# Recommender forward pass: embedding lookups, pairwise dot interactions, three-layer MLP

A Trainium2 kernel in raw Bass, and a series of changes to it. Each change is traced through the code, then its result is given.

The kernel looks up 27 embedding fields for 512 samples, forms their pairwise dot products and feeds them, with dense features, to a three-layer MLP. Large tables are gathered by indirect DMAs and transposed on PE; eight small tables, one of them for the second half of the batch only, are multiplied by one-hot matrices. ACT copies each small table to `top`, the DVE puts the remainder in `low` and compares ids into the ring `hot`, and PE accumulates both products in PSUM. PE and ACT walk the stage list `ORDER_OF_STAGES`, and the DVE walks it with its lookup compares one unit ahead. Counting semaphores order the reuse of SBUF slots and PSUM banks between engines.

## The inputs

The reference program's inputs, by name, type and shape:

~~~text
dense_ctx: float32 [512, 16]
ids: int32 [512, 27]
tbl_0: float32 [1000, 128]
tbl_1: float32 [125000, 128]
tbl_2: float32 [1250, 128]
tbl_3: float32 [1250, 128]
tbl_4: float32 [1250, 128]
tbl_5: float32 [12500, 128]
tbl_6: float32 [1000, 128]
tbl_7: float32 [1000, 128]
tbl_8: float32 [12500, 128]
tbl_9: float32 [12500, 128]
tbl_10: float32 [1000, 128]
tbl_11: float32 [12500, 128]
tbl_12: float32 [12500, 128]
tbl_13: float32 [1000, 128]
tbl_14: float32 [1000, 128]
tbl_15: float32 [12500, 128]
tbl_16: float32 [1250, 128]
tbl_17: float32 [1000, 128]
tbl_18: float32 [1250, 128]
tbl_19: float32 [12500, 128]
tbl_20: float32 [1250, 128]
tbl_21: float32 [12500, 128]
tbl_22: float32 [1250, 128]
tbl_23: float32 [1250, 128]
tbl_24: float32 [1250, 128]
tbl_25: float32 [1250, 128]
tbl_26: float32 [1250, 128]
W_top1: float32 [367, 512]
b_top1: float32 [512]
W_top2: float32 [512, 256]
b_top2: float32 [256]
W_top3: float32 [256, 1]
~~~

## The kernel

This version passes the check below.

~~~python
import concourse.bass as bass
from concourse import mybir
from contextlib import ExitStack
VOCAB = [1000, 125000, 1250, 1250, 1250, 12500, 1000, 1000, 12500, 12500, 1000, 12500, 12500, 1000, 1000,
         12500, 1250, 1000, 1250, 12500, 1250, 12500, 1250, 1250, 1250, 1250, 1250]
NF = len(VOCAB)
P = 128
BATCH = 512
BT = BATCH // P
FP = 32
S = 4
NG = P // S
JQ = 3
NC = NF // JQ
IN = NF - 1
WIDE = (S - 1) * FP + IN
NI = [min(JQ * (c + 1) - 1, IN) for c in range(NC)]
ROW0 = [sum(NI[:c]) for c in range(NC + 1)]
ZR = ROW0[NC]
DENSE = 16
DENSE_PRODUCTS = ((0, 0), (0, 1), (1, 0), (1, 1), (0, 2), (2, 0))
H1, H2 = 512, 256
M1, M2 = H1 // P, H2 // P
KP = 125
SMALL = [f for f in range(NF) if VOCAB[f] == 1000]
LARGER = [f for f in range(NF) if VOCAB[f] == 1250][:1]
ONEHOT = SMALL + LARGER
KT = [VOCAB[f] // KP for f in ONEHOT]
NO, NO0 = len(ONEHOT), len(SMALL)
TILE0 = [sum(KT[:t]) if t < NO0 else 2 * KT[0] * (t - NO0) for t in range(NO)]
GATHER = [f for f in range(NF) if f not in ONEHOT]
ORDER = GATHER + ONEHOT[::-1]
NGA = [NF - NO0, NF - NO]
CH = 4
CHUNKS = [[list(range(a, min(a + CH, NGA[b // 2]))) for a in range(0, NGA[b // 2], CH)] for b in range(BT)]
CHUNKS[-1][-1:] = [CHUNKS[-1][-1][:-1], CHUNKS[-1][-1][-1:]]
CHUNK0 = [sum(len(CHUNKS[a]) for a in range(b)) for b in range(BT + 1)]
UNITS = [(0, t) for t in range(NO0)] + [(1, t) for t in range(NO)]
HALF = BATCH // 2
KG = 2
GROUP0 = [sum(KT[t] // KG for _, t in UNITS[:u]) for u in range(len(UNITS) + 1)]
RING = 5
WARM = 13
AHEAD = 2
SPLIT_AT = [t - AHEAD if t < NO0 else NO0 + 2 * (t - NO0) + 4 for t in range(NO)]
ROWS = 6
RAW = 3
SETS = 8
SQ = NG // SETS
EARLY = 1
ALTERNATE = NO0 + EARLY
FILL = {
    0: dict(first=(1, 1, 0), second=(1, 1, 0), layer1=(1, 1, 0), layer2=(1, 2, 0), layer3=(0, 0, 1)),
    1: dict(first=(1, 1, 0), second=(1, 1, 0), layer1=(1, 1, 0), layer2=(0, 2, 0), layer3=(0, 0, 1)),
    2: dict(first=(0, 2, 0), second=(0, 1, 0), layer1=(0, 1, 0), layer2=(0, 2, 0), layer3=(0, 0, 1)),
    3: dict(first=(0, 0, 0), second=(0, 0, 0), layer1=(0, 0, 0), layer2=(0, 0, 0), layer3=(0, 0, 0)),
}
def order():
    units = [("look_up", u, 0) for u in range(len(UNITS))]
    chunks = [[("rows", b, c) for c in range(len(CHUNKS[b]))] for b in range(BT)] + [[]]
    def take(queue, n):
        taken = queue[:n]
        del queue[:n]
        return taken
    out = take(units, 2)
    while len(units) > NO:
        out += take(units, 1) + take(chunks[0], 1)
    for _ in range(EARLY):
        out += take(units, 1) + take(chunks[0], 1)
    out += chunks[0]
    sets = [[("dots", b, h) for h in range(SETS)] for b in range(BT)] + [[]]
    for b in range(BT):
        out += sets[b]
        for stage in ("first", "second", "layer1", "layer2", "layer3"):
            n_units, n_chunks, n_sets = FILL[b][stage]
            out += take(units, n_units) + take(chunks[b + 1], n_chunks) + take(sets[b + 1], n_sets)
            out.append((stage, b, 0))
        if b == 1:
            out += units
        out += chunks[b + 1]
    return out
ORDER_OF_STAGES = order()
def count_before(kind, stage):
    return sum(x[0] == kind for x in ORDER_OF_STAGES[:ORDER_OF_STAGES.index(stage)])
def compare_ahead(stages):
    units = [x for x in stages if x[0] == "look_up"]
    out = [units[0]]
    for x in stages:
        if x[0] != "look_up":
            out.append(x)
        elif x != units[-1]:
            out.append(units[units.index(x) + 1])
    return out
def tower(nc, tables, gather_ids, onehot_ids, minus_first_rows, identity, dense_t, w_dense, w1, b1, w2, b2, w3, y):
    fp32, fp32r, fp16, i32 = mybir.dt.float32, mybir.dt.float32r, mybir.dt.float16, mybir.dt.int32
    bf16 = mybir.dt.bfloat16
    ALU = mybir.AluOpType
    ACT = mybir.ActivationFunctionType
    with ExitStack() as ctx:
        def sb(name, shape, dt):
            return ctx.enter_context(nc.sbuf_tensor(name, shape, dt))
        def sem(name):
            return ctx.enter_context(nc.semaphore(name))
        ids_sb = sb("ids_sb", [P, BT, NF], i32)
        ident = sb("ident", [P, P], fp32)
        minus_row0 = sb("minus_row0", [P, 2], fp32)
        scratch = sb("scratch", [P, 1], bf16)
        warm = sb("warm", [P, BATCH], bf16)
        w1_sb = sb("w1_sb", [ZR, JQ, H1], fp32)
        parts = sb("parts", [2 * DENSE, 3, BATCH], bf16)
        denseK = sb("denseK", [len(DENSE_PRODUCTS) * DENSE, BATCH], bf16)
        w_denseK = sb("w_denseK", [len(DENSE_PRODUCTS) * DENSE, H1], bf16)
        b1_sb = sb("b1_sb", [P, M1], fp32)
        w2_sb = sb("w2_sb", [P, M1, H2], fp32)
        b2_sb = sb("b2_sb", [P, M2], fp32)
        w3_sb = sb("w3_sb", [P, M2], fp32)
        rows = sb("rows", [P, ROWS, CH, P], fp32)
        rowsT = sb("rowsT", [P, BATCH, FP], fp32)
        raw = sb("raw", [KP, RAW, max(KT) * P], fp32)
        top = sb("top", [KP, sum(KT[:NO0]), P], fp32r)
        low = sb("low", [KP, sum(KT[:NO0]), P], fp32r)
        raw_ids = sb("raw_ids", [P, RAW, BATCH], i32)
        ids_wide = sb("ids_wide", [KP, NO, BATCH], fp16)
        hot = sb("hot", [KP, RING, KG, HALF], fp32r)
        dots = sb("dots", [WIDE, 2, NF, NG], fp32)
        dotsQ = sb("dotsQ", [JQ * NG, S, ZR], fp32)
        dotsT = sb("dotsT", [ZR, JQ, BATCH], fp32)
        dense = dotsT[0:2 * DENSE, 0, :]
        rest = dotsT[0:2 * DENSE, 1, :]
        h1 = sb("h1", [P, M1, P], fp32)
        h2 = sb("h2", [P, M2, P], fp32)
        y_sb = sb("y_sb", [1, BATCH], fp32)
        ps = ctx.enter_context(nc.psum_tensor("ps", [P, 8, 512], fp32))
        TR = [0, 1]
        DOT = [4, 5]
        Z0, Z1 = 2, 3
        Q0, Q1 = 6, 7
        FIRST = [(Q0, (0, 1, 2)), (Q1, (3, 4)), (Z0, (5, 6)), (Z1, (7, 8))]
        HID = [Z0, Z1, Q0, Q1]
        def acc(u):
            return ps[:, DOT[0] if u >= ALTERNATE else Q1 if u % 2 else Z1, 0:HALF]
        ids_in = sem("ids_in")
        ident_in = sem("ident_in")
        row0_in = sem("row0_in")
        raw_ids_in = [sem(f"raw_ids_in{t}") for t in range(NO)]
        mlp_in = sem("mlp_in")
        dense_in = sem("dense_in")
        parts_ready = sem("parts_ready")
        denseK_in = sem("denseK_in")
        raw_in = [sem(f"raw_in{t}") for t in range(NO)]
        rows_in = [[sem(f"rows_in{b}_{c}") for c in range(len(CHUNKS[b]))] for b in range(BT)]
        warm_ready = sem("warm_ready")
        pads_zero = sem("pads_zero")
        ids_stored = sem("ids_stored")
        top_ready = sem("top_ready")
        low_ready = sem("low_ready")
        hot_ready = sem("hot_ready")
        hot_used = sem("hot_used")
        acc_stored = sem("acc_stored")
        tr_ready = sem("tr_ready")
        tr_stored = sem("tr_stored")
        dots_ready = sem("dots_ready")
        dots_dve_stored = sem("dots_dve_stored")
        dots_act_stored = sem("dots_act_stored")
        q_ready = sem("q_ready")
        q_dve_stored = sem("q_dve_stored")
        q_act_stored = sem("q_act_stored")
        z_ready = sem("z_ready")
        z_dve_stored = sem("z_dve_stored")
        z_act_stored = sem("z_act_stored")
        h1_ready = sem("h1_ready")
        h1_dve_stored = sem("h1_dve_stored")
        h1_act_stored = sem("h1_act_stored")
        h2_ready = sem("h2_ready")
        h2_dve_stored = sem("h2_dve_stored")
        h2_act_stored = sem("h2_act_stored")
        y_ready = sem("y_ready")
        y_stored = sem("y_stored")
        y_out = sem("y_out")
        block = ctx.enter_context(nc.Block())
        @block.sync
        def _(sp):
            def load_ids(t):
                sp.dma_start(raw_ids[:, t % RAW, :], onehot_ids[t:t + 1, :].broadcast_to([P, BATCH])).then_inc(raw_ids_in[t], 16)
            def load_table(t):
                src = tables[ONEHOT[t]].rearrange("(p k) d -> p (k d)", k=KT[t])
                for a, b in ((0, 120), (120, KP)):
                    sp.dma_start(raw[a:b, t % RAW, 0:KT[t] * P], src[a:b, :]).then_inc(raw_in[t], 16)
            sp.dma_start(ids_sb[:], gather_ids).then_inc(ids_in, 16)
            sp.dma_start(minus_row0[:], minus_first_rows).then_inc(row0_in, 16)
            load_table(0)
            for t in range(1, NO0):
                if t >= RAW:
                    sp.wait_ge(ids_stored, t - RAW + 1)
                load_ids(t)
                if t >= RAW:
                    sp.wait_ge(low_ready, t - RAW + 1)
                load_table(t)
                if t == 1:
                    sp.dma_start(ident[:], identity).then_inc(ident_in, 16)
            sp.dma_start(dotsT[0:DENSE, 0, :], dense_t).then_inc(dense_in, 16)
            sp.dma_start(dotsT[DENSE:2 * DENSE, 0, :], w_dense).then_inc(dense_in, 16)
            sp.wait_ge(acc_stored, NO0)
            for q in range(JQ):
                sp.dma_start(w1_sb[:, q, :], w1[:, q, :]).then_inc(mlp_in, 16)
            for dst, src in ((b1_sb[:], b1), (w2_sb[:], w2), (b2_sb[:], b2), (w3_sb[:], w3)):
                sp.dma_start(dst, src).then_inc(mlp_in, 16)
            sp.wait_ge(parts_ready, 4)
            for n, (a, b) in enumerate(DENSE_PRODUCTS):
                rows_n = slice(n * DENSE, (n + 1) * DENSE)
                sp.dma_start(denseK[rows_n, :], parts[0:DENSE, a, :]).then_inc(denseK_in, 16)
                sp.dma_start(w_denseK[rows_n, :], parts[DENSE:2 * DENSE, b, :]).then_inc(denseK_in, 16)
            for t in range(NO0, NO):
                sp.wait_ge(ids_stored, t - RAW + 1)
                load_ids(t)
                sp.wait_ge(low_ready, t - RAW + 1)
                load_table(t)
            sp.wait_ge(y_stored, BT)
            sp.dma_start(y, y_sb[:]).then_inc(y_out, 16)
            sp.wait_ge(y_out, 16)
        @block.gpsimd
        def _(pool):
            pool.wait_ge(ids_in, 16)
            for b in range(BT):
                for c, chunk in enumerate(CHUNKS[b]):
                    i = CHUNK0[b] + c
                    if i >= ROWS:
                        pool.wait_ge(tr_ready, i - ROWS + 1)
                    for k, n in enumerate(chunk):
                        f = ORDER[n]
                        nc.gpsimd.indirect_dma_start(
                            out=rows[:, i % ROWS, k, :], out_offset=None, in_=tables[f],
                            in_offset=bass.IndirectOffsetOnAxis(ap=ids_sb[:, b, f:f + 1], axis=0),
                        ).then_inc(rows_in[b][c], 16)
        @block.tensor
        def _(pe):
            def keep_warm(n):
                for _ in range(n):
                    nc.tensor.matmul(ps[:, DOT[0], :], warm[:, 0:P], warm[:], start=True, stop=True)
            def look_up(u):
                half, t = UNITS[u]
                if half == 0 or t >= NO0:
                    pe.wait_ge(top_ready, t + 1)
                    pe.wait_ge(low_ready, t + 1)
                if u < ALTERNATE:
                    if u >= 2:
                        pe.wait_ge(acc_stored, u - 1)
                else:
                    if u > ALTERNATE:
                        pe.wait_ge(acc_stored, u)
                    sets = count_before("dots", ("look_up", u, 0))
                    if sets:
                        pe.wait_ge(dots_dve_stored, (sets - 1) // 2 * 2 + 1)
                        pe.wait_ge(dots_act_stored, (sets - 1) // 2 * 2 + 1)
                for k in range(KT[t]):
                    i, n = GROUP0[u] + k // KG, k % KG
                    if n == 0:
                        pe.wait_ge(hot_ready, i + 1)
                    hot_k = hot[:, i % RING, n, :]
                    nc.tensor.matmul(acc(u), top[:, TILE0[t] + k, :], hot_k, start=(k == 0), stop=False)
                    last = nc.tensor.matmul(acc(u), low[:, TILE0[t] + k, :], hot_k, start=False,
                                            stop=(k == KT[t] - 1))
                    if n == KG - 1:
                        last.then_inc(hot_used, 1)
            def transpose_rows(b, c):
                i = CHUNK0[b] + c
                if i == 0:
                    pe.wait_ge(ident_in, 16)
                pe.wait_ge(rows_in[b][c], 16 * len(CHUNKS[b][c]))
                if i >= 2:
                    pe.wait_ge(tr_stored, i - 1)
                for n in range(len(CHUNKS[b][c])):
                    last = nc.tensor.transpose(ps[:, TR[i % 2], n * P:(n + 1) * P], rows[:, i % ROWS, n, :], ident[:])
                last.then_inc(tr_ready, 1)
            def multiply_rows(b, h):
                i = b * SETS + h
                if h == 0:
                    pe.wait_ge(pads_zero, b // 2 + 1)
                    pe.wait_ge(tr_stored, CHUNK0[b + 1])
                if h == 0:
                    pe.wait_ge(acc_stored, len(UNITS) if b >= 2 else NO0)
                units = count_before("look_up", ("dots", b, h))
                if i % 2 == 0 and units > ALTERNATE:
                    pe.wait_ge(acc_stored, units)
                if i >= 2:
                    pe.wait_ge(dots_dve_stored, i - 1)
                    pe.wait_ge(dots_act_stored, i - 1)
                for g in range(SQ):
                    at = b * P + (h * SQ + g) * S
                    four = rowsT[:, at:at + S, :]
                    out = ps[0:WIDE, DOT[i % 2], g * S * NF:(g + 1) * S * NF].rearrange("p (s j) -> p s j", s=S)
                    last = nc.tensor.matmul(out, four.rearrange("p s f -> p (s f)")[:, 0:WIDE], four[:, :, 0:NF],
                                            start=True, stop=True)
                last.then_inc(dots_ready, 1)
            def first_transposes(b):
                pe.wait_ge(dots_dve_stored, (b + 1) * SETS)
                pe.wait_ge(dots_act_stored, (b + 1) * SETS)
                if b:
                    pe.wait_ge(y_stored, b)
                for bank, sets in FIRST:
                    for n, c in enumerate(sets):
                        last = nc.tensor.transpose(ps[0:JQ * NG, bank, n * P:n * P + WIDE],
                                                   dots[:, b % 2, c * JQ:(c + 1) * JQ, :].rearrange("p q g -> p (q g)"),
                                                   ident[0:WIDE, 0:WIDE])
                    last.then_inc(q_ready, 1)
            def second_transposes(b):
                pe.wait_ge(q_dve_stored, b + 1)
                pe.wait_ge(q_act_stored, b + 1)
                for bank, pair in ((Q0, (0, 1)), (Q1, (2, 3))):
                    for n, s in enumerate(pair):
                        last = nc.tensor.transpose(ps[0:ZR, bank, n * JQ * NG:(n + 1) * JQ * NG], dotsQ[:, s, :], ident[0:JQ * NG, 0:JQ * NG])
                    last.then_inc(z_ready, 1)
            def layer1(b):
                if b == 0:
                    pe.wait_ge(mlp_in, (JQ + 4) * 16)
                for m in range(M1):
                    for q in range(JQ):
                        if m == 0:
                            pe.wait_ge(z_dve_stored, JQ * b + q + 1)
                            pe.wait_ge(z_act_stored, JQ * b + q + 1)
                        nc.tensor.matmul(ps[:, HID[m], 0:P], w1_sb[:, q, m * P:(m + 1) * P],
                                         dotsT[:, q, b * P:(b + 1) * P], start=(q == 0), stop=False)
                    if b == 0 and m == 0:
                        pe.wait_ge(denseK_in, 2 * len(DENSE_PRODUCTS) * 16)
                    last = nc.tensor.matmul(ps[:, HID[m], 0:P], w_denseK[:, m * P:(m + 1) * P],
                                            denseK[:, b * P:(b + 1) * P], start=False, stop=True)
                    last.then_inc(h1_ready, 1)
            def layer2(b):
                seen = 0
                for m, k in ((0, 0), (0, 1), (0, 2), (1, 0), (0, 3), (1, 1), (1, 2), (1, 3)):
                    if k == seen:
                        pe.wait_ge((h1_dve_stored, h1_act_stored)[k % 2], 2 * b + k // 2 + 1)
                        seen += 1
                    last = nc.tensor.matmul(ps[:, HID[m], 0:P], w2_sb[:, k, m * P:(m + 1) * P],
                                            h1[:, k, :], start=(k == 0), stop=(k == M1 - 1))
                    if k == M1 - 1:
                        last.then_inc(h2_ready, 1)
            def layer3(b):
                for k in range(M2):
                    pe.wait_ge((h2_dve_stored, h2_act_stored)[k], b + 1)
                    last = nc.tensor.matmul(ps[0:1, Q0, 0:P], w3_sb[:, k:k + 1], h2[:, k, :],
                                            start=(k == 0), stop=(k == M2 - 1))
                last.then_inc(y_ready, 1)
            pe.wait_ge(warm_ready, 1)
            keep_warm(WARM)
            for stage, b, n in ORDER_OF_STAGES:
                if stage == "look_up":
                    look_up(b)
                elif stage == "rows":
                    transpose_rows(b, n)
                elif stage == "dots":
                    multiply_rows(b, n)
                elif stage == "first":
                    first_transposes(b)
                elif stage == "second":
                    second_transposes(b)
                elif stage == "layer1":
                    layer1(b)
                elif stage == "layer2":
                    layer2(b)
                else:
                    layer3(b)
        def store_dots(copy, b, h, lanes):
            for s in lanes:
                part = slice(s * FP, min((s + 1) * FP, WIDE))
                src = ps[part, DOT[(b * SETS + h) % 2], 0:SQ * S * NF].rearrange(
                    "p (g s j) -> p j g s", g=SQ, s=S)[:, :, :, s]
                last = copy(dots[part, b % 2, :, h * SQ:(h + 1) * SQ], src)
            return last
        def store_first(wait, copy, b, places):
            for place in places:
                bank, sets = FIRST[place]
                wait(q_ready, len(FIRST) * b + place + 1)
                for n, c in enumerate(sets):
                    src = ps[0:JQ * NG, bank, n * P:(n + 1) * P].rearrange("p (s i) -> p s i", s=S)
                    last = copy(dotsQ[:, :, ROW0[c]:ROW0[c + 1]], src[:, :, 0:NI[c]])
            return last
        def store_second(copy, b, pair, q):
            src = ps[0:ZR, (Q0, Q1)[pair], 0:2 * JQ * NG].rearrange("p (s q g) -> p q s g", s=2, q=JQ)
            dst = dotsT[0:ZR, :, b * P + pair * 2 * NG:b * P + (pair + 1) * 2 * NG]
            return copy(dst.rearrange("p q (s g) -> p q s g", s=2)[:, q], src[:, q])
        @block.scalar
        def _(act):
            def take_top(t):
                act.wait_ge(raw_in[t], 32)
                if t >= NO0:
                    act.wait_ge(hot_used, GROUP0[NO0 + 2 * (t - NO0) + 2])
                nc.scalar.copy(top[:, TILE0[t]:TILE0[t] + KT[t], :].rearrange("p k d -> p (k d)"),
                               raw[:, t % RAW, 0:KT[t] * P]).then_inc(top_ready, 1)
            def store_ids(t):
                act.wait_ge(raw_ids_in[t], 16)
                nc.scalar.activation(ids_wide[:, t, :], raw_ids[0:KP, t % RAW, :], ACT.Identity,
                                     bias=minus_row0[0:KP, t // NO0:t // NO0 + 1]).then_inc(ids_stored, 1)
            def look_up(u):
                half, t = UNITS[u]
                for t_next in range(AHEAD, NO):
                    if SPLIT_AT[t_next] == u:
                        store_ids(t_next)
                        take_top(t_next)
                act.wait_ge(hot_used, GROUP0[u + 1])
                nc.scalar.copy(rowsT[:, half * HALF:(half + 1) * HALF, NF - 1 - t], acc(u)).then_inc(acc_stored, 1)
            def store_rows(b, c):
                i = CHUNK0[b] + c
                act.wait_ge(tr_ready, i + 1)
                n, w = CHUNKS[b][c][0], len(CHUNKS[b][c])
                src = ps[:, TR[i % 2], 0:w * P].rearrange("p (f s) -> p s f", f=w)
                nc.scalar.copy(rowsT[:, b * P:(b + 1) * P, n:n + w], src).then_inc(tr_stored, 1)
            act.dma_start(raw_ids[:, 0, :], onehot_ids[0:1, :].broadcast_to([P, BATCH])).then_inc(raw_ids_in[0], 16)
            act.wait_ge(warm_ready, 1)
            nc.scalar.activation(scratch[:], warm[:, 0:1], ACT.Identity)
            act.wait_ge(row0_in, 16)
            for t in range(AHEAD):
                store_ids(t)
                take_top(t)
            for stage, b, n in ORDER_OF_STAGES:
                if stage == "look_up":
                    look_up(b)
                elif stage == "rows":
                    store_rows(b, n)
                elif stage == "dots":
                    act.wait_ge(dots_ready, b * SETS + n + 1)
                    store_dots(nc.scalar.copy, b, n, (2, 3)).then_inc(dots_act_stored, 1)
                elif stage == "first":
                    store_first(act.wait_ge, nc.scalar.copy, b, (1, 3)).then_inc(q_act_stored, 1)
                elif stage == "second":
                    act.wait_ge(z_ready, 2 * b + 2)
                    for q in range(JQ):
                        store_second(nc.scalar.copy, b, 1, q).then_inc(z_act_stored, 1)
                elif stage == "layer1":
                    for m in (1, 3):
                        act.wait_ge(h1_ready, M1 * b + m + 1)
                        nc.scalar.activation(h1[:, m, :], ps[:, HID[m], 0:P],
                                             ACT.Relu, bias=b1_sb[:, m:m + 1]).then_inc(h1_act_stored, 1)
                elif stage == "layer2":
                    act.wait_ge(h2_ready, M2 * b + 2)
                    nc.scalar.activation(h2[:, 1, :], ps[:, HID[1], 0:P],
                                         ACT.Relu, bias=b2_sb[:, 1:2]).then_inc(h2_act_stored, 1)
        @block.vector
        def _(dve):
            def take_low(t):
                dve.wait_ge(top_ready, t + 1)
                tiles = slice(TILE0[t], TILE0[t] + KT[t])
                nc.vector.tensor_tensor(low[:, tiles, :].rearrange("p k d -> p (k d)"), raw[:, t % RAW, 0:KT[t] * P],
                                        top[:, tiles, :].rearrange("p k d -> p (k d)"), ALU.subtract).then_inc(low_ready, 1)
            def split_dense(step):
                if step == 0:
                    dve.wait_ge(dense_in, 32)
                    last = nc.vector.tensor_copy(parts[:, 0, :], dense)
                else:
                    dve.wait_ge(parts_ready, step)
                if step == 1:
                    last = nc.vector.tensor_tensor(rest, dense, parts[:, 0, :], ALU.subtract)
                elif step == 2:
                    last = nc.vector.tensor_copy(parts[:, 1, :], rest)
                elif step == 3:
                    last = nc.vector.tensor_tensor(parts[:, 2, :], rest, parts[:, 1, :], ALU.subtract)
                last.then_inc(parts_ready, 1)
            def look_up(u):
                half, t = UNITS[u]
                if u and (half == 0 or t >= NO0):
                    take_low(t)
                if half == 0 or t >= NO0:
                    dve.wait_ge(ids_stored, t + 1)
                ids = ids_wide[:, t, half * HALF:(half + 1) * HALF]
                for k in range(KT[t]):
                    i, n = GROUP0[u] + k // KG, k % KG
                    if n == 0 and i >= RING:
                        dve.wait_ge(hot_used, i - RING + 1)
                    last = nc.vector.tensor_scalar(hot[:, i % RING, n, :], ids, float(k), None,
                                                   ALU.is_equal)
                    if n == KG - 1:
                        last.then_inc(hot_ready, 1)
                if u == 0:
                    take_low(0)
            def zero_pads(half):
                nc.vector.memset(rowsT[:, half * HALF:(half + 1) * HALF, NF:FP], 0.0).then_inc(pads_zero, 1)
            nc.vector.memset(warm[:], 0.0).then_inc(warm_ready, 1)
            zero_pads(0)
            for stage, b, n in compare_ahead(ORDER_OF_STAGES):
                if stage == "look_up":
                    look_up(b)
                elif stage == "dots":
                    dve.wait_ge(dots_ready, b * SETS + n + 1)
                    store_dots(nc.vector.tensor_copy, b, n, (0, 1)).then_inc(dots_dve_stored, 1)
                    if b == 0 and n < 4:
                        split_dense(n)
                elif stage == "first":
                    store_first(dve.wait_ge, nc.vector.tensor_copy, b, (0, 2)).then_inc(q_dve_stored, 1)
                elif stage == "second":
                    dve.wait_ge(z_ready, 2 * b + 1)
                    for q in range(JQ):
                        store_second(nc.vector.tensor_copy, b, 0, q).then_inc(z_dve_stored, 1)
                elif stage == "layer1":
                    for m in (0, 2):
                        dve.wait_ge(h1_ready, M1 * b + m + 1)
                        nc.vector.tensor_scalar(h1[:, m, :], ps[:, HID[m], 0:P], b1_sb[:, m:m + 1], 0.0,
                                                ALU.add, ALU.max).then_inc(h1_dve_stored, 1)
                elif stage == "layer2":
                    dve.wait_ge(h2_ready, M2 * b + 1)
                    nc.vector.tensor_scalar(h2[:, 0, :], ps[:, HID[0], 0:P],
                                            b2_sb[:, 0:1], 0.0, ALU.add, ALU.max).then_inc(h2_dve_stored, 1)
                elif stage == "layer3":
                    if b == 0:
                        zero_pads(1)
                    dve.wait_ge(y_ready, b + 1)
                    nc.vector.tensor_copy(y_sb[:, b * P:(b + 1) * P], ps[0:1, Q0, 0:P]).then_inc(y_stored, 1)
def kernel(**inputs):
    import numpy as np
    import concourse.bacc as bacc
    from concourse.bass_utils import run_bass_kernel_spmd
    ids = np.asarray(inputs["ids"]).reshape(BT, S, NG, NF).transpose(2, 1, 0, 3).reshape(P, BT, NF)
    onehot_ids = ids[:, :, ONEHOT].transpose(2, 1, 0).reshape(NO, BATCH)
    w_top1 = np.asarray(inputs["W_top1"])
    w1 = np.zeros((ZR, JQ, H1), w_top1.dtype)
    for j in range(1, NF):
        for i in range(j):
            a, c = sorted((ORDER[i], ORDER[j]))
            w1[ROW0[j // JQ] + i, j % JQ] = w_top1[a * NF - a * (a + 1) // 2 + c - a - 1]
    args = {
        "gather_ids": ids,
        "onehot_ids": onehot_ids,
        "identity": np.eye(P, dtype=np.float32),
        "minus_first_rows": -np.outer(np.arange(P), (KT[0], KT[-1])).astype(np.float32),
        "dense_t": np.asarray(inputs["dense_ctx"]).T,
        "w_dense": w_top1[NF * (NF - 1) // 2:],
        "w1": w1,
        "b1": np.asarray(inputs["b_top1"]).reshape(M1, P).T,
        "w2": np.asarray(inputs["W_top2"]).reshape(M1, P, H2).transpose(1, 0, 2),
        "b2": np.asarray(inputs["b_top2"]).reshape(M2, P).T,
        "w3": np.asarray(inputs["W_top3"]).reshape(M2, P).T,
    }
    nc = bacc.Bacc("TRN2", target_bir_lowering=False, num_devices=1)
    arrays = {}
    def dram(name, a):
        arrays[name] = np.ascontiguousarray(a)
        return nc.dram_tensor(name, arrays[name].shape, mybir.dt.from_np(arrays[name].dtype), kind="ExternalInput").ap()
    tables = [dram(f"tbl_{f}", inputs[f"tbl_{f}"]) for f in range(NF)]
    args = {name: dram(name, a) for name, a in args.items()}
    y = nc.dram_tensor("y", (1, BATCH), mybir.dt.float32, kind="ExternalOutput").ap()
    tower(nc, tables, y=y, **args)
    r = run_bass_kernel_spmd(nc, [arrays], core_ids=[0])
    return r.results[0]["y"].reshape(BATCH, 1)
~~~

## The check

Each version is built for the chip and then run in the instruction-level simulator with its race detector on. The run must end, and the outputs must be finite and agree with the reference within bounds. A version can fail by a data race (a PSUM bank conflict among them), a semaphore race, a deadlock, NaN or inf, wrong values, a read of memory that it has not written, or a refusal by the build. The simulator fills memory that was never written with NaN and refuses most reads of bytes that still belong to an earlier tile.

## Change 1, to the kernel above

~~~diff
--- before.py
+++ after.py
@@ -52,7 +52,7 @@
 FILL = {
     0: dict(first=(1, 1, 0), second=(1, 1, 0), layer1=(1, 1, 0), layer2=(1, 2, 0), layer3=(0, 0, 1)),
     1: dict(first=(1, 1, 0), second=(1, 1, 0), layer1=(1, 1, 0), layer2=(0, 2, 0), layer3=(0, 0, 1)),
-    2: dict(first=(0, 2, 0), second=(0, 1, 0), layer1=(0, 1, 0), layer2=(0, 2, 0), layer3=(0, 0, 1)),
+    2: dict(first=(0, 1, 0), second=(0, 1, 0), layer1=(0, 1, 0), layer2=(0, 1, 0), layer3=(0, 2, 0)),
     3: dict(first=(0, 0, 0), second=(0, 0, 0), layer1=(0, 0, 0), layer2=(0, 0, 0), layer3=(0, 0, 0)),
 }
 def order():
@@ -104,8 +104,8 @@
         ids_sb = sb("ids_sb", [P, BT, NF], i32)
         ident = sb("ident", [P, P], fp32)
         minus_row0 = sb("minus_row0", [P, 2], fp32)
+        warm = sb("warm", [P, BATCH], bf16)
         scratch = sb("scratch", [P, 1], bf16)
-        warm = sb("warm", [P, BATCH], bf16)
         w1_sb = sb("w1_sb", [ZR, JQ, H1], fp32)
         parts = sb("parts", [2 * DENSE, 3, BATCH], bf16)
         denseK = sb("denseK", [len(DENSE_PRODUCTS) * DENSE, BATCH], bf16)
@@ -181,7 +181,8 @@
         @block.sync
         def _(sp):
             def load_ids(t):
-                sp.dma_start(raw_ids[:, t % RAW, :], onehot_ids[t:t + 1, :].broadcast_to([P, BATCH])).then_inc(raw_ids_in[t], 16)
+                src = onehot_ids[t:t + 1, :].broadcast_to([P, BATCH])
+                sp.dma_start(raw_ids[:, t % RAW, :], src).then_inc(raw_ids_in[t], 16)
             def load_table(t):
                 src = tables[ONEHOT[t]].rearrange("(p k) d -> p (k d)", k=KT[t])
                 for a, b in ((0, 120), (120, KP)):
@@ -275,9 +276,8 @@
             def multiply_rows(b, h):
                 i = b * SETS + h
                 if h == 0:
-                    pe.wait_ge(pads_zero, b // 2 + 1)
+                    pe.wait_ge(pads_zero, 1)
                     pe.wait_ge(tr_stored, CHUNK0[b + 1])
-                if h == 0:
                     pe.wait_ge(acc_stored, len(UNITS) if b >= 2 else NO0)
                 units = count_before("look_up", ("dots", b, h))
                 if i % 2 == 0 and units > ALTERNATE:
@@ -308,7 +308,8 @@
                 pe.wait_ge(q_act_stored, b + 1)
                 for bank, pair in ((Q0, (0, 1)), (Q1, (2, 3))):
                     for n, s in enumerate(pair):
-                        last = nc.tensor.transpose(ps[0:ZR, bank, n * JQ * NG:(n + 1) * JQ * NG], dotsQ[:, s, :], ident[0:JQ * NG, 0:JQ * NG])
+                        last = nc.tensor.transpose(ps[0:ZR, bank, n * JQ * NG:(n + 1) * JQ * NG],
+                                                   dotsQ[:, s, :], ident[0:JQ * NG, 0:JQ * NG])
                     last.then_inc(z_ready, 1)
             def layer1(b):
                 if b == 0:
@@ -457,7 +458,7 @@
                 last.then_inc(parts_ready, 1)
             def look_up(u):
                 half, t = UNITS[u]
-                if u and (half == 0 or t >= NO0):
+                if u >= 2 and (half == 0 or t >= NO0):
                     take_low(t)
                 if half == 0 or t >= NO0:
                     dve.wait_ge(ids_stored, t + 1)
@@ -470,12 +471,10 @@
                                                    ALU.is_equal)
                     if n == KG - 1:
                         last.then_inc(hot_ready, 1)
-                if u == 0:
-                    take_low(0)
-            def zero_pads(half):
-                nc.vector.memset(rowsT[:, half * HALF:(half + 1) * HALF, NF:FP], 0.0).then_inc(pads_zero, 1)
+                if u < 2:
+                    take_low(t)
             nc.vector.memset(warm[:], 0.0).then_inc(warm_ready, 1)
-            zero_pads(0)
+            nc.vector.memset(rowsT[:, :, NF:FP], 0.0).then_inc(pads_zero, 1)
             for stage, b, n in compare_ahead(ORDER_OF_STAGES):
                 if stage == "look_up":
                     look_up(b)
@@ -500,8 +499,6 @@
                     nc.vector.tensor_scalar(h2[:, 0, :], ps[:, HID[0], 0:P],
                                             b2_sb[:, 0:1], 0.0, ALU.add, ALU.max).then_inc(h2_dve_stored, 1)
                 elif stage == "layer3":
-                    if b == 0:
-                        zero_pads(1)
                     dve.wait_ge(y_ready, b + 1)
                     nc.vector.tensor_copy(y_sb[:, b * P:(b + 1) * P], ps[0:1, Q0, 0:P]).then_inc(y_stored, 1)
 def kernel(**inputs):
~~~

It zeroes all of `rowsT`'s pad columns in one early memset, runs `take_low(1)` after unit 1's compares instead of before, redistributes `FILL[2]`, and reorders or rewraps some lines. Two things are to be checked: whether the DVE's `hot_used` waits in unit 1 can be met before `low_ready` reaches 2, and whether every pad column `multiply_rows` reads is zeroed before `pads_zero` reaches 1.

On the DVE, unit 0 compares into `hot` groups 0 to 3, then `take_low(0)` brings `low_ready` to 1. Unit 1 compares into groups 4 to 7; with `RING = 5`, groups 5, 6 and 7 wait for `hot_used` 1, 2 and 3. PE's `look_up(0)` asks for `top_ready` 1, `low_ready` 1 and `hot_ready` 1 to 4, and its four groups raise `hot_used` to 4. Unit 1's waits are therefore met with `low_ready` at 1. `take_low(1)` follows and needs `top_ready` 2, which ACT's `range(AHEAD)` loop gives.

The memset covers `rowsT[:, :, NF:FP]`, columns 27 to 31 of all 512 positions, and is the increment of `pads_zero`. `multiply_rows` reads 122 flat columns of `four`, pads of three positions included, up to `at` = 508. Its `h == 0` call waits for `pads_zero` 1, and later sets follow it on PE. ACT's writes to `rowsT` stay in columns 0 to 26.

`FILL[2]` takes the six chunks of batch tile 3 as 1, 1, 1, 1 and 2, so all precede `("dots", 3, 0)`, whose `tr_stored` wait is 21.

Verdict: it passes the check.

Result: the version passed the check.

## Change 2, on top of change 1

This one passes the check and is taken as given; a later change starts from it.

~~~diff
--- before.py
+++ after.py
@@ -133,8 +133,7 @@
         ps = ctx.enter_context(nc.psum_tensor("ps", [P, 8, 512], fp32))
         TR = [0, 1]
         DOT = [4, 5]
-        Z0, Z1 = 2, 3
-        Q0, Q1 = 6, 7
+        Q0, Q1, Z0, Z1 = 6, 7, 2, 3
         FIRST = [(Q0, (0, 1, 2)), (Q1, (3, 4)), (Z0, (5, 6)), (Z1, (7, 8))]
         HID = [Z0, Z1, Q0, Q1]
         def acc(u):
@@ -181,8 +180,7 @@
         @block.sync
         def _(sp):
             def load_ids(t):
-                src = onehot_ids[t:t + 1, :].broadcast_to([P, BATCH])
-                sp.dma_start(raw_ids[:, t % RAW, :], src).then_inc(raw_ids_in[t], 16)
+                sp.dma_start(raw_ids[:, t % RAW, :], onehot_ids[t:t + 1, :].broadcast_to([P, BATCH])).then_inc(raw_ids_in[t], 16)
             def load_table(t):
                 src = tables[ONEHOT[t]].rearrange("(p k) d -> p (k d)", k=KT[t])
                 for a, b in ((0, 120), (120, KP)):
~~~

## Change 3, to the kernel above

~~~diff
--- before.py
+++ after.py
@@ -457,7 +457,7 @@
                 last.then_inc(parts_ready, 1)
             def look_up(u):
                 half, t = UNITS[u]
-                if u and (half == 0 or t >= NO0):
+                if u >= 2 and (half == 0 or t >= NO0):
                     take_low(t)
                 if half == 0 or t >= NO0:
                     dve.wait_ge(ids_stored, t + 1)
~~~

It changes the condition under which the DVE's `look_up` calls `take_low(t)` before the compares from `u` to `u >= 2`. Two things are to be checked: whether `load_table` refills a `raw` slot only after its previous table's reads by `take_top` and `take_low`, and whether `take_low` runs once per table, so that `low_ready` at `t + 1` means `low` holds table `t`.

`take_low` is now called before the compares for `u >= 2`, and as `take_low(0)` after unit 0's, so for t = 0, 2, 3, 4, 5, 6, 7. `load_table(3)` refills slot 0 at `low_ready` 1, after `take_low(0)`. `load_table(4)` refills slot 1 at `low_ready` 2, which `take_low(2)` gives after waiting for `top_ready` 3, so `take_top(1)` is over. Later refills also come no earlier than their reads.

PE's `look_up(1)` waits for `low_ready` 2. The DVE reaches `take_low(2)`, because unit 1's groups 5 to 7 need only `hot_used` 1 to 3 from PE's unit 0. That second increment opens the wait, and PE reads `low[:, TILE0[t] + k, :]` with `TILE0[1]` = 8. `take_low(0)` wrote tiles 0 to 7 and `take_low(2)` tiles 16 to 23; tiles 8 to 15 are unwritten.

The missing increment is a second fault: PE's `look_up(6)` waits for 7, given at the DVE's unit 14, while the DVE's group 29 waits for `hot_used` 25 from that same unit 6. PE meets unit 1 first, and reads uninitialised `low`.

Verdict: it reads memory that it has not written, or goes out of bounds.

Result: the version read memory that it had not written, or went out of bounds.

~~~text
RuntimeError: Attempt to read data for sbuf tensor low (id: 23) accessed memory that's uninitialized
~~~

## Change 4, on top of change 2

~~~diff
--- before.py
+++ after.py
@@ -39,12 +39,14 @@
 HALF = BATCH // 2
 KG = 2
 GROUP0 = [sum(KT[t] // KG for _, t in UNITS[:u]) for u in range(len(UNITS) + 1)]
-RING = 5
+RING = 8
 WARM = 13
 AHEAD = 2
 SPLIT_AT = [t - AHEAD if t < NO0 else NO0 + 2 * (t - NO0) + 4 for t in range(NO)]
 ROWS = 6
 RAW = 3
+RAW_IDS = 5
+LATE_IDS = 13
 SETS = 8
 SQ = NG // SETS
 EARLY = 1
@@ -119,8 +121,8 @@
         raw = sb("raw", [KP, RAW, max(KT) * P], fp32)
         top = sb("top", [KP, sum(KT[:NO0]), P], fp32r)
         low = sb("low", [KP, sum(KT[:NO0]), P], fp32r)
-        raw_ids = sb("raw_ids", [P, RAW, BATCH], i32)
-        ids_wide = sb("ids_wide", [KP, NO, BATCH], fp16)
+        raw_ids = sb("raw_ids", [P, RAW_IDS, HALF], i32)
+        ids_wide = sb("ids_wide", [KP, AHEAD + 1, HALF], fp16)
         hot = sb("hot", [KP, RING, KG, HALF], fp32r)
         dots = sb("dots", [WIDE, 2, NF, NG], fp32)
         dotsQ = sb("dotsQ", [JQ * NG, S, ZR], fp32)
@@ -141,7 +143,7 @@
         ids_in = sem("ids_in")
         ident_in = sem("ident_in")
         row0_in = sem("row0_in")
-        raw_ids_in = [sem(f"raw_ids_in{t}") for t in range(NO)]
+        raw_ids_in = [sem(f"raw_ids_in{u}") for u in range(len(UNITS))]
         mlp_in = sem("mlp_in")
         dense_in = sem("dense_in")
         parts_ready = sem("parts_ready")
@@ -176,11 +178,16 @@
         y_ready = sem("y_ready")
         y_stored = sem("y_stored")
         y_out = sem("y_out")
+        def unit_ids(u):
+            half, t = UNITS[u]
+            return onehot_ids[t:t + 1, half * HALF:(half + 1) * HALF].broadcast_to([P, HALF])
         block = ctx.enter_context(nc.Block())
         @block.sync
         def _(sp):
-            def load_ids(t):
-                sp.dma_start(raw_ids[:, t % RAW, :], onehot_ids[t:t + 1, :].broadcast_to([P, BATCH])).then_inc(raw_ids_in[t], 16)
+            def load_ids(u):
+                if u >= RAW_IDS:
+                    sp.wait_ge(ids_stored, u - RAW_IDS + 1)
+                sp.dma_start(raw_ids[:, u % RAW_IDS, :], unit_ids(u)).then_inc(raw_ids_in[u], 16)
             def load_table(t):
                 src = tables[ONEHOT[t]].rearrange("(p k) d -> p (k d)", k=KT[t])
                 for a, b in ((0, 120), (120, KP)):
@@ -189,8 +196,6 @@
             sp.dma_start(minus_row0[:], minus_first_rows).then_inc(row0_in, 16)
             load_table(0)
             for t in range(1, NO0):
-                if t >= RAW:
-                    sp.wait_ge(ids_stored, t - RAW + 1)
                 load_ids(t)
                 if t >= RAW:
                     sp.wait_ge(low_ready, t - RAW + 1)
@@ -199,7 +204,11 @@
                     sp.dma_start(ident[:], identity).then_inc(ident_in, 16)
             sp.dma_start(dotsT[0:DENSE, 0, :], dense_t).then_inc(dense_in, 16)
             sp.dma_start(dotsT[DENSE:2 * DENSE, 0, :], w_dense).then_inc(dense_in, 16)
+            for u in range(NO0, ALTERNATE + AHEAD):
+                load_ids(u)
             sp.wait_ge(acc_stored, NO0)
+            for u in range(ALTERNATE + AHEAD, LATE_IDS):
+                load_ids(u)
             for q in range(JQ):
                 sp.dma_start(w1_sb[:, q, :], w1[:, q, :]).then_inc(mlp_in, 16)
             for dst, src in ((b1_sb[:], b1), (w2_sb[:], w2), (b2_sb[:], b2), (w3_sb[:], w3)):
@@ -210,10 +219,10 @@
                 sp.dma_start(denseK[rows_n, :], parts[0:DENSE, a, :]).then_inc(denseK_in, 16)
                 sp.dma_start(w_denseK[rows_n, :], parts[DENSE:2 * DENSE, b, :]).then_inc(denseK_in, 16)
             for t in range(NO0, NO):
-                sp.wait_ge(ids_stored, t - RAW + 1)
-                load_ids(t)
                 sp.wait_ge(low_ready, t - RAW + 1)
                 load_table(t)
+            for u in range(LATE_IDS, len(UNITS)):
+                load_ids(u)
             sp.wait_ge(y_stored, BT)
             sp.dma_start(y, y_sb[:]).then_inc(y_out, 16)
             sp.wait_ge(y_out, 16)
@@ -386,15 +395,19 @@
                     act.wait_ge(hot_used, GROUP0[NO0 + 2 * (t - NO0) + 2])
                 nc.scalar.copy(top[:, TILE0[t]:TILE0[t] + KT[t], :].rearrange("p k d -> p (k d)"),
                                raw[:, t % RAW, 0:KT[t] * P]).then_inc(top_ready, 1)
-            def store_ids(t):
-                act.wait_ge(raw_ids_in[t], 16)
-                nc.scalar.activation(ids_wide[:, t, :], raw_ids[0:KP, t % RAW, :], ACT.Identity,
-                                     bias=minus_row0[0:KP, t // NO0:t // NO0 + 1]).then_inc(ids_stored, 1)
+            def store_ids(u):
+                act.wait_ge(raw_ids_in[u], 16)
+                if u > AHEAD:
+                    act.wait_ge(hot_ready, GROUP0[u - AHEAD])
+                larger = UNITS[u][1] // NO0
+                nc.scalar.activation(ids_wide[:, u % (AHEAD + 1), :], raw_ids[0:KP, u % RAW_IDS, :], ACT.Identity,
+                                     bias=minus_row0[0:KP, larger:larger + 1]).then_inc(ids_stored, 1)
             def look_up(u):
                 half, t = UNITS[u]
+                if u + AHEAD < len(UNITS):
+                    store_ids(u + AHEAD)
                 for t_next in range(AHEAD, NO):
                     if SPLIT_AT[t_next] == u:
-                        store_ids(t_next)
                         take_top(t_next)
                 act.wait_ge(hot_used, GROUP0[u + 1])
                 nc.scalar.copy(rowsT[:, half * HALF:(half + 1) * HALF, NF - 1 - t], acc(u)).then_inc(acc_stored, 1)
@@ -404,7 +417,7 @@
                 n, w = CHUNKS[b][c][0], len(CHUNKS[b][c])
                 src = ps[:, TR[i % 2], 0:w * P].rearrange("p (f s) -> p s f", f=w)
                 nc.scalar.copy(rowsT[:, b * P:(b + 1) * P, n:n + w], src).then_inc(tr_stored, 1)
-            act.dma_start(raw_ids[:, 0, :], onehot_ids[0:1, :].broadcast_to([P, BATCH])).then_inc(raw_ids_in[0], 16)
+            act.dma_start(raw_ids[:, 0, :], unit_ids(0)).then_inc(raw_ids_in[0], 16)
             act.wait_ge(warm_ready, 1)
             nc.scalar.activation(scratch[:], warm[:, 0:1], ACT.Identity)
             act.wait_ge(row0_in, 16)
@@ -458,9 +471,8 @@
                 half, t = UNITS[u]
                 if u >= 2 and (half == 0 or t >= NO0):
                     take_low(t)
-                if half == 0 or t >= NO0:
-                    dve.wait_ge(ids_stored, t + 1)
-                ids = ids_wide[:, t, half * HALF:(half + 1) * HALF]
+                dve.wait_ge(ids_stored, u + 1)
+                ids = ids_wide[:, u % (AHEAD + 1), :]
                 for k in range(KT[t]):
                     i, n = GROUP0[u] + k // KG, k % KG
                     if n == 0 and i >= RING:
~~~

It loads and widens ids per unit of `HALF` columns, through five `raw_ids` slots and three `ids_wide` slots, moves the id loads on the sync queue, and deepens `hot` to eight groups. Two things are to be checked: whether `store_ids` overwrites an `ids_wide` slot only after its last compare, and whether sync's waits before each `load_ids` can be met without the ids it loads.

`ids_wide` has 3 slots, so `store_ids(u)` overwrites the ids of unit u − 3. For `u > AHEAD` ACT first waits for `hot_ready` at `GROUP0[u - AHEAD]`, the group count of units 0 to u − 3. The increment sits on a group's second compare, and VectorE's queue is strict FIFO (the Trainium skill's PSUM page), so unit u − 3's reads are over. The wait is reachable: `store_ids(u)` runs in ACT's `look_up(u - 2)`, and ACT's `look_up(u - 3)` before it already waited for `hot_used` at that same count.

`load_ids(u)` waits for `ids_stored` u − 4, given by `store_ids(u - 5)`, the same `raw_ids` slot's reader. Sync's `low_ready` waits before ids 7 stop at `take_low(3)`. Ids 1 to 9 precede the `acc_stored` 7 wait, and ACT's `look_up(6)` needs only ids 8. Ids 10 to 12 follow; ids 10 are first wanted in `look_up(8)`. Ids 13 and 14 follow `parts_ready` 4, given during tile 0's dots, before unit 8 in the stage list, and `low_ready` 5; ACT wants ids 13 in `look_up(11)`.

`hot` grows by 6,144 bytes, while `raw_ids` and `ids_wide` shrink by 7,680.

Verdict: it passes the check.

Result: the version passed the check.
